# A change to a kernel

A Trainium2 kernel in raw Bass. Each change is traced through the code before it is run; then its result is given, and at the end why.

## The inputs

From the reference program:

~~~python
kernel_name = 'mk_gnn_resnorm_d2_gnn_r8_f3c02a'
~~~

The reference program's inputs, by name, type and shape:

~~~text
x: float32 [1250, 768]
src: int32 [40000]
dst: int32 [40000]
edge_type_3: int32 [40000]
node_type_3: int32 [1250]
L0_gnn_W_fc: float32 [64, 64]
L0_gnn_attn_l: float32 [12, 64]
L0_gnn_attn_r: float32 [12, 64]
L0_gnn_W_res: float32 [64, 64]
L1_gnn_node_emb: float32 [3, 128]
L1_gnn_w_rel1: float32 [3, 896, 896]
L1_gnn_w_root1: float32 [896, 896]
L1_gnn_b1: float32 [896]
L1_gnn_w_rel2: float32 [3, 896, 768]
L1_gnn_w_root2: float32 [896, 768]
L1_gnn_b2: float32 [768]
L1_gnn_w_rel3: float32 [3, 768, 768]
L1_gnn_w_root3: float32 [768, 768]
L1_gnn_b3: float32 [768]
~~~

## The kernel

This version passes the check below. Parts that the changes do not touch are left out, as marked.

~~~python
import itertools
from contextlib import ExitStack
import concourse.bass as bass
from concourse import mybir
ALU = mybir.AluOpType
ACT = mybir.ActivationFunctionType
AX = mybir.AxisListType
F32 = mybir.dt.float32
F32R = mybir.dt.float32r
BF16 = mybir.dt.bfloat16
FP16 = mybir.dt.float16
I32 = mybir.dt.int32
U16 = mybir.dt.uint16
N = 1250
T = 125
NT = N // T
E = 40000
CH = 125
NCH = E // CH
CG = 4
REM_R = 4
LANES = 128
NRUN = NCH // CG
EQ = 4
EJ = NCH // EQ
R = 3
WD = 25
NW = N // WD
WT = T // WD
KEY = R * WD
BANK = NT // 2
MAGIC = 12582912.0
EXACT = 4096.0
WITHIN = "the kernel's own arithmetic keeps 0 <= lo < hi <= NRUN: hi = max(last + 1, 1), lo <= hi - 1"
H = 12
HH = H // 2
HD = 64
# ... lines 38 to 42 left out
NOEDGE = 1e30
A1_K = 2 * H
ROWS = [(0, 418), (418, 416), (834, 416)]
def count_matrices(nc, io, dram, csum, nbr, a1_high, a1_low, a2_col, a_rows, under, stored, proj_out, rows_out, ident):
    stage, csf, xs, xT, res, iota_key, row, rowp, num = under
    with ExitStack() as ctx:
        sb = lambda name, shape, dt: ctx.enter_context(nc.sbuf_tensor(name, shape, dt))
        ps = lambda name, shape, dt: ctx.enter_context(nc.psum_tensor(name, shape, dt))
        sem = lambda name: ctx.enter_context(nc.semaphore(name))
# ... lines 52 to 63 left out
        wst = sb("window_start", [NW, 2], F32)
        hit = sb("hits", [NW, 3, NRUN], F32)
        rng = sb("ranges", [NW, 4], F32)
# ... lines 67 to 84 left out
        row_in = sem("row_in"); rem_ready = sem("rem_ready"); consts = sem("consts"); dv = sem("dv")
        rng_ready = sem("rng_ready")
# ... lines 87 to 97 left out
        def tile_staged(eng, tt, b):
            eng.wait_ge(evac[0], (tt * WT + (3, WT)[b]) * 2)
            eng.wait_ge(evac[1], (tt * WT + (2, WT)[b]) * 2)
        def run_range(eng, w):
            both = nc.s_assert_within(eng.value_load(tab[0:1, bass.ds(w, 1)]), 0, NRUN * 128 + NRUN,
                                      skip_runtime_bounds_check_because=WITHIN)
            return (nc.s_assert_within(eng.snap(both >> 7), 0, NRUN - 1, skip_runtime_bounds_check_because=WITHIN),
                    nc.s_assert_within(eng.snap(both & 127), 1, NRUN, skip_runtime_bounds_check_because=WITHIN))
        block = ctx.enter_context(nc.Block())
        @block.sync
        def _(sp):
            for n, name in enumerate(("src", "dst", "edge_type_3")):
                sp.dma_start(raw[:, n], io[name].rearrange("(q j p) -> j q p", q=EQ, j=EJ)).then_inc(raw_in, 16)
            for b in range(2):
                sp.dma_start(wfc2[:, b], io["L0_gnn_W_fc"]).then_inc(w_in, 16)
                sp.dma_start(wres2[:, b], io["L0_gnn_W_res"]).then_inc(w_in, 16)
            sp.dma_start(attn[0:H, :], io["L0_gnn_attn_l"]).then_inc(w_in, 16)
            sp.dma_start(attn[H:2 * H, :], io["L0_gnn_attn_r"]).then_inc(w_in, 16)
            sp.dma_start(xs[:], io["x"][0:T, :]).then_inc(x_in, 16)
            sp.wait_ge(ends_ready, 2)
            with nc.allow_non_contiguous_dma(reason="640 numbers"):
                sp.dma_start(dram["ends"].rearrange("m (q j) -> j m q", q=EQ), ends[:]).then_inc(ends_out, 16)
            sp.wait_ge(ends_out, 16)
            for m in range(2):
                sp.dma_start(row[:, m], dram["ends"][m:m + 1, :].to_broadcast([NW, NCH])).then_inc(row_in, 16)
# ... lines 123 to 129 stand in the diff
                    sp.dma_start(xs[:], io["x"][bass.ds((g + 1) * T, T), :]).then_inc(x_in, 16)
                sp.wait_ge(proj_kept, g * 5 + 5)
                sp.dma_start(dram["res"][bass.ds(g * T, T), :], res[:].rearrange("p m f -> p (m f)")).then_inc(proj_out, 16)
# ... lines 133 to 149 stand in the diff
            counted = dict(allow_small_or_imprecise_dtypes=True)
            nc.gpsimd.memset(u[:], 0.0).then_inc(cleared, 1)
            nc.gpsimd.memset(wresT[:], 0.0).then_inc(cleared, 1)
            nc.gpsimd.iota(iota_rem[:], [[1, T], [0, CG]], channel_multiplier=0, **counted).then_inc(consts, 1)
            nc.gpsimd.iota(iota_key[:], [[R * N, NT], [N, R], [1, WD]], channel_multiplier=0, **counted).then_inc(consts, 1)
            nc.gpsimd.iota(minus_w[:], [[-WD, NW]], channel_multiplier=0, **counted).then_inc(consts, 1)
            nc.gpsimd.iota(num[:, 0], [[1, NRUN]], base=1, channel_multiplier=0, **counted).then_inc(consts, 1)
            nc.gpsimd.iota(num[:, 1], [[-1, NRUN]], base=NRUN, channel_multiplier=0, **counted).then_inc(consts, 1)
            nc.gpsimd.iota(wst[:], [[WD - 1, 2]], channel_multiplier=WD, **counted).then_inc(consts, 1)
            nc.gpsimd.memset(oh_rem[:, :, T + 1:LANES, :], 0.0).then_inc(consts, 1)
            nc.gpsimd.memset(oh_rem[:, :, T:T + 1, :], 1.0).then_inc(consts, 1)
            nc.gpsimd.memset(nob[:], NOEDGE).then_inc(consts, 1)
            nc.gpsimd.memset(zero[:], 0.0).then_inc(consts, 1)
            for g in range(NT):
                pool.wait_ge(proj_kept, 5 * g + 5)
                if g:
                    pool.wait_ge(rows_out, 32 * g)
# ... lines 167 to 170 left out
        def _(dve):
# ... lines 172 to 174 left out
            nc.vector.tensor_scalar(stile[:], flt[:, 0], float((1 - T) / 2), 1.0 / T, ALU.add, ALU.mult).then_inc(magic, 1)
# ... lines 176 to 180 left out
            nc.vector.scalar_tensor_tensor(out=rem[:], in0=stile[:], scalar=-float(T), in1=flt[:, 0],
                                           op0=ALU.mult, op1=ALU.add).then_inc(keyed, 1)
            nc.vector.scalar_tensor_tensor(out=key[:], in0=stile[:], scalar=float(R), in1=flt[:, 2],
                                           op0=ALU.mult, op1=ALU.add).then_inc(magic, 1)
            dve.wait_ge(magic, 4)
            nc.vector.scalar_tensor_tensor(out=key[:], in0=key[:], scalar=float(N), in1=flt[:, 1],
                                           op0=ALU.mult, op1=ALU.add).then_inc(keyed, 1)
            nc.vector.tensor_reduce(ends[:, 0], flt[:, 1], AX.X, ALU.min).then_inc(ends_ready, 1)
            nc.vector.tensor_reduce(ends[:, 1], flt[:, 1], AX.X, ALU.max).then_inc(ends_ready, 1)
# ... lines 190 to 204 left out
                dve.wait_ge(turned, m + 1)
                nc.vector.tensor_copy(edge[:, m], tp[0:CH, m, 0:NCH]).then_inc(edges_ready, 1)
# ... lines 207 to 241 stand in the diff
            dve.wait_ge(edges_ready, 2)
            items = [dve.alloc_register(f"items_dve{p}") for p in range(2)]
            for p in range(2):
                dve.reg_mov(items[p], 0)
            def one_hots(tt, i):
                w, p = tt * (2 * WT) + i, i % 2
                with dve.Fori(*run_range(dve, w)) as q:
                    n = dve.snap(items[p])
                    for b in range(CG):
                        dve.wait_ge(oh_used[p][b], n)
                        c = q * CG + b
                        nc.vector.tensor_scalar(oh_key[:, p, b], iota_key[:].rearrange("e s r d -> e (s r d)"),
                                                edge[:, 1, bass.ds(c, 1)], minus_w[:, bass.ds(w, 1)],
                                                ALU.subtract, ALU.is_equal).then_inc(oh_ready[p][b], 1)
                    dve.reg_add(items[p], items[p], 1)
            def add_counts(tt, b):
                tile_staged(dve, tt, b)
# ... lines 259 to 261 left out
                nc.vector.tensor_tensor(csf[:], stage[0:T, b, 0], stage[0:T, b, 1], ALU.add).then_inc(half, 1)
                dve.wait_ge(half, g + 1)
                nc.vector.tensor_tensor(csf[:], csf[:], stage[0:T, b, 2], ALU.add).then_inc(summed, 1)
            def tile(tt, b, before=None):
                for i in range(WT):
                    one_hots(tt, b * WT + i)
                    if i == 1 and before:
                        add_counts(*before)
# ... lines 270 to 292 left out
            def tile(tt, b):
                g = tt * 2 + b
                act.wait_ge(stored[b], tt * (16 * (R + 1)))
                if not (isinstance(g, int) and g == 0):
                    act.wait_ge(summed, g - 1)
                for i in range(WT):
                    w = b * WT + i
                    act.wait_ge(win_full[w % 2], tt * WT + w // 2 + 1)
                    for m in range(2):
                        nc.scalar.copy(
                            stage[:, b, :, m * BANK:(m + 1) * BANK, i * WD:(i + 1) * WD],
                            win[0:T + 1, w % 2, m, 0:BANK * KEY].rearrange("p (s r d) -> p r s d", s=BANK, r=R)
                        ).then_inc(evac[w % 2], 1)
                    if i == 0:
                        keep_turned(g)
                    if i == 2:
                        keep_products(g)
# ... lines 310 to 328 left out
        def _(pe):
            pe.wait_ge(keyed, 2)
            for m, ed in enumerate((rem[:], key[:])):
                for q in range(EQ):
                    ins = nc.tensor.transpose(tp[0:CH, m, q * EJ:(q + 1) * EJ], ed[:, q], ident[0:EJ, 0:EJ])
# ... lines 334 to 351 left out
            def window(tt, w):
# ... lines 353 to 358 left out
                with pe.Fori(lo, hi) as q:
                    n = pe.snap(items[p])
                    for b in range(CG):
                        pe.wait_ge(oh_ready[p][b], n + 1)
                        for m in range(2):
                            ins = nc.tensor.matmul(win[:, p, m, 0:BANK * KEY], oh_rem[:, bass.ds(q, 1), :, b].rearrange("e q s -> e (q s)"),
# ... lines 365 to 369 left out
            def turn_x(g):
# ... lines 371 to 374 left out
                for k in range(KX):
                    ins = nc.tensor.transpose(tp[:, k // 3, (k % 3) * T:(k % 3 + 1) * T],
# ... lines 377 to 383 left out
            def scores(g):
                for k in range(KX):
                    nc.tensor.matmul(sc[0:T, 0, 0:2 * H], xT[:, k // 3, k % 3], u[:, k], start=k == 0, stop=k == KX - 1)
                for k in range(KX):
                    ins = nc.tensor.matmul(sc[0:H, 1, 0:T], u[:, k, 0:H], xT[:, k // 3, k % 3],
                                           start=k == 0, stop=k == KX - 1)
                ins.then_inc(proj_done, 1)
            def turn_sum(tt, b, last=False):
# ... lines 392 to 395 left out
                for s in range(NT):
                    ins = nc.tensor.transpose(tp[0:T, s // 4, (s % 4) * T:(s % 4 + 1) * T], csf[:, s],
                                              ident[0:T, 0:T])
                ins.then_inc(turned_c, 1)
            def tile(tt, b):
                g = tt * 2 + b
                for i in range(WT):
                    window(tt, b * WT + i)
                    if i == 0:
                        turn_x(g)
                    if i == 1:
                        residual(g)
                        scores(g)
# ... lines 409 to 417 left out
def identity(nc, ident):
    with nc.semaphore("id_zero") as id_zero, nc.semaphore("id_done") as id_done, nc.Block() as block:
        @block.gpsimd
        def _(pool):
            nc.gpsimd.memset(ident[:], 0.0).then_inc(id_zero, 1)
            pool.wait_ge(id_zero, 1)
            nc.gpsimd.affine_select(out=ident[:], in_=ident[:], compare_op=ALU.not_equal, fill=1.0, base=0,
# ... lines 425 to 435 stand in the diff
    with ExitStack() as ctx:
        sb = lambda name, shape, dt: ctx.enter_context(nc.sbuf_tensor(name, shape, dt))
        ps = lambda name, shape, dt: ctx.enter_context(nc.psum_tensor(name, shape, dt))
        sem = lambda name: ctx.enter_context(nc.semaphore(name))
        pw = sb("pw", [T, 3, N], F32)
        lowb = sb("low_spread", [T, 2, N], F32)
        junk = sb("junk", [T, 2, N], BF16)
        wfc = sb("wfc", [HD, HD], F32)
        wfcT = sb("wfcT", [HD + 1, HD + 1], F32)
        tops = sb("tops", [T, NU], F32)
        steps = sb("bias_steps", [T, 7, NT], F32)
        lows_of = sb("low_cols", [T, 2, 3, NT], F32)
        pick = sb("pick_rows", [128, H + 1], F32R)
        row = sb("low_rows", [3 * NT, T], F32)
        den = sb("den", [T, 2, NT // 2], F32)
        rden = sb("rden", [T, 2, NT // 2], F32)
        nt = sb("nt", [T, NT], I32)
        ntf = sb("ntf", [T, NT], F32)
# ... lines 454 to 463 stand in the diff
        a1, r1 = spreads[0:T, 0:N], spreads[0:T, N:2 * N]
        pc = ps("head_sums", [128, 3 * 512], F32)
        po = pc[0:HD + 1]
        pd = pc[:, 0:512]
        turned_low = pc[0:3 * NT, N:N + T]
        turned_emb = spreads[:, 384:384 + R]
        sums = spreads[0:T, 0:1024].rearrange("p (m c) -> p m c", m=2)[:, :, 0:NT // 2 * (HD + 1)].rearrange(
            "p m (t f) -> p m t f", f=HD + 1)
        small_in = sem("small_in"); picked = sem("picked"); deg_in = sem("deg_in"); emb_turned = sem("emb_turned"); emb_kept = sem("emb_kept"); wfc_in = sem("wfc_in"); x_in = [sem(f"x_in{b}") for b in range(2)]
        res_in = sem("res_in")
        low_out = sem("low_out"); low_in = [sem(f"low_in{b}") for b in range(2)]
        r1_in = [sem(f"r1_in{b}") for b in range(2)]; r1_set = sem("r1_set"); widened = sem("widened"); zed = sem("zed")
# ... lines 476 to 482 stand in the diff
        o_kept = sem("o_kept"); o_turned = sem("o_turned"); denned = sem("denned"); shared = sem("shared")
        res_added = sem("res_added")
        block = ctx.enter_context(nc.Block())
        @block.sync
        def _(sp):
            def load_x(h):
                if h >= 2:
                    sp.wait_ge(x_in[h % 2], 16 * (h // 2))
                sp.dma_start(x[:, :, h, 0:HD], io["x"][:, h * HD:(h + 1) * HD].rearrange("(t p) f -> p t f", p=T)
                             ).then_inc(x_in[h % 2], 16)
            def spread_low(h):
                sp.wait_ge(low_kept, h + 1)
                sp.dma_start(dram["low"][h].rearrange("m (t p) -> (m t) p", p=T), row[:]).then_inc(low_out, 16)
# ... lines 496 to 498 left out
                sp.dma_start(a_rows[rows_of(h), :], dram["low"][h, 0:2]).then_inc(r1_in[h % 2], 16)
                if h >= 2:
                    sp.wait_ge(zed, (h - 1) * NT)
# ... lines 502 to 527 stand in the diff
        def _(pool):
            counted = dict(allow_small_or_imprecise_dtypes=True)
            nc.gpsimd.tensor_tensor(pick[0:A1_K, 0:H], ident[0:A1_K, 0:H], ident[0:A1_K, H:2 * H], ALU.add).then_inc(picked, 1)
            nc.gpsimd.tensor_scalar(pick[0:66, H:H + 1], ident[0:66, 0:1], 0.0, 1.0, ALU.mult, ALU.add).then_inc(picked, 1)
# ... lines 532 to 535 left out
            def lows(h):
                a2, at, n = a2_col[:, :, h], [steps[:, j] for j in range(7)], h * 8
                pool.wait_ge(maxed, (h + 1) * NT)
                pool.wait_ge(low_ready, 3 * h)
                nc.gpsimd.tensor_tensor(at[0], tops[:, h * NT:(h + 1) * NT], a2, ALU.add).then_inc(bias_step, 1)
                nc.gpsimd.tensor_scalar(at[5], a2, SLOPE, None, ALU.mult).then_inc(bias_step, 1)
                pool.wait_ge(bias_step, n + 1)
                nc.gpsimd.tensor_scalar(at[1], at[0], 0.0, 1.0 - SLOPE, ALU.max, ALU.mult).then_inc(bias_step, 1)
                nc.gpsimd.tensor_scalar(at[2], at[0], SLOPE, None, ALU.mult).then_inc(bias_step, 1)
                pool.wait_ge(bias_step, n + 4)
                nc.gpsimd.tensor_tensor(at[3], at[1], at[2], ALU.add).then_inc(bias_step, 1)
                nc.gpsimd.tensor_scalar(at[4], at[0], -GONE, None, ALU.is_gt).then_inc(bias_step, 1)
                pool.wait_ge(bias_step, n + 6)
                nc.gpsimd.tensor_tensor(at[3], at[3], at[4], ALU.mult).then_inc(bias_step, 1)
# ... lines 550 to 556 left out
                nc.gpsimd.tensor_copy(high.bitcast(F32R), at[6]).then_inc(low_ready, 1)
                pool.wait_ge(low_ready, 3 * h + 2)
# ... lines 559 to 571 stand in the diff
                    pool.wait_ge(res_in, 16)
                at = res[:, :, h * HD:(h + 1) * HD]
                nc.gpsimd.tensor_tensor(at, share.rearrange("p m t f -> p (m t) f"), at, ALU.add).then_inc(res_added, 1)
            def kinds_and_zeros():
                pool.wait_ge(maxed, NU)
# ... lines 577 to 581 left out
                nc.gpsimd.memset(emb_cols[:], 0.0).then_inc(kinds, 1)
                pool.wait_ge(kinds, 4)
                nc.gpsimd.memset(hot_rows[64:TY].bitcast(F32), 0.0).then_inc(kinds, 1)
# ... lines 585 to 587 left out
            for u in range(NU):
# ... lines 589 to 592 left out
                if s == 3 and h >= 2:
                    add(h - 2)
                if s == 5 and h == H - 2:
                    kinds_and_zeros()
            add(H - 2)
            add(H - 1)
        @block.scalar
        def _(act):
# ... lines 601 to 611 stand in the diff
                nc.scalar.copy(row[:], turned_low).then_inc(low_kept, 1)
            def keep_sums(h):
                act.wait_ge(summed, (h + 1) * NT)
# ... lines 615 to 626 stand in the diff
                h, s = divmod(u, NT)
                if u + 1 < NU:
                    bend(u + 1)
                exponent(u)
                if s == 2 and h:
                    keep_sums(h - 1)
                    if h + 1 < H:
                        keep_low(h + 1)
            keep_sums(H - 1)
        @block.vector
        def _(dve):
            def degrees():
                dve.wait_ge(deg_in, 16)
                nc.vector.tensor_reduce(deg, part.rearrange("q s d -> q d s"), AX.X, ALU.add).then_inc(dc, 1)
                dve.wait_ge(dc, 1)
                nc.vector.tensor_reduce(top_col[:], deg, AX.X, ALU.max).then_inc(most_in, 1)
# ... lines 643 to 655 stand in the diff
                nc.vector.tensor_copy(ntf[:], nt[:]).then_inc(dc, 1)
                nc.vector.tensor_copy(kinds_at, kinds_at.bitcast(I32)).then_inc(dc, 1)
                dve.wait_ge(dc, 4)
                nc.vector.tensor_tensor(hot[:], kind[:, :, 0:TY],
                                        ntf[:, :, None].to_broadcast([T, NT, TY]), ALU.is_equal)
                nc.vector.tensor_scalar(hot_rows[0:64], kinds_at, kind_col[:], None, ALU.is_equal)
            def emb_columns():
                dve.wait_ge(emb_turned, 1)
                for c in range(3):
                    nc.vector.tensor_copy(emb_cols[:, c * 32:c * 32 + R], turned_emb).then_inc(emb_kept, 1)
            def best(u):
                h, t = divmod(u, NT)
# ... lines 668 to 685 stand in the diff
                nc.vector.tensor_scalar(den[:], sums[:, :, :, HD], 1e-30, None, ALU.max).then_inc(denned, 1)
                dve.wait_ge(denned, 2 * h + 1)
                nc.vector.reciprocal(rden[:], den[:]).then_inc(denned, 1)
                dve.wait_ge(denned, 2 * h + 2)
                dve.wait_ge(res_added, h)
                nc.vector.tensor_tensor(share, sums[:, :, :, 0:HD],
                                        rden[:, :, :, None].to_broadcast([T, 2, NT // 2, HD]), ALU.mult).then_inc(shared, 1)
            for t in range(NT):
                best(t)
# ... lines 695 to 730 stand in the diff
                    ins = nc.tensor.matmul(r1[:, o:o + w], pick[at, H:H + 1].to_broadcast([2, T]),
                                           a_rows[at, o:o + w].bitcast(F32R), start=True, stop=True)
                ins.then_inc(r1_set, 1)
            def turn_low(h):
                pe.wait_ge(low_ready, 3 * h + 3)
                pe.wait_ge(low_kept, h)
                nc.tensor.transpose(turned_low, lows_of[:, h % 2].rearrange("p m t -> p (m t)"), ident[0:T, 0:T]).then_inc(low_turned, 1)
            def gather(u):
                h, s = divmod(u, NT)
                pe.wait_ge(weighed, u + 1)
                if s == 0:
                    pe.wait_ge(x_in[h % 2], 16 * (h // 2 + 1))
                    if h == 0:
                        pe.wait_ge(ones, 1)
                    pe.wait_ge(o_kept, h)
# ... lines 746 to 752 stand in the diff
            def turn_sums(h):
                pe.wait_ge(o_kept, h + 1)
                pe.wait_ge(maxed, min(h + 4, H) * NT)
                pe.wait_ge(shared, h)
                for t in range(NT):
                    ins = nc.tensor.matmul(sums[:, t // 5, t % 5], oT[:, t], wfcT[:], start=True, stop=True)
                ins.then_inc(o_turned, 1)
            pe.wait_ge(picked, 2)
            pe.wait_ge(rows_out, 32 * NT)
            spread(0)
            pe.wait_ge(wfc_in, 16)
# ... lines 764 to 771 stand in the diff
            for u in range(NU):
                h, s = divmod(u, NT)
# ... lines 774 to 782 left out
                if h == H - 1 and s == 3:
                    pe.wait_ge(small_in, 48)
                    pe.wait_ge(shared, H - 2)
                    nc.tensor.transpose(turned_emb, emb, ident[0:R, 0:R]).then_inc(emb_turned, 1)
# ... lines 787 to 790 left out
WIDE = max(w for _, w in ROWS)
TY = 64 + R
WS = 3
PA = 7
# ... lines 795 to 804 left out
STEPS = []
# ... lines 806 to 825 left out
LAST = STEPS[-1]
# ... lines 827 to 837 left out
def rgcn_layers(nc, io, dram, out, ident, accT, back, emb_w, g_hi, g_lo, gs, bias, hot, hot_rows, emb_cols, many,
# ... lines 839 to 841 left out
    with ExitStack() as ctx:
        sem = lambda name: ctx.enter_context(nc.semaphore(name))
        sb = lambda name, shape: ctx.enter_context(nc.sbuf_tensor(name, shape, F32))
        pb = ctx.enter_context(nc.psum_tensor("banks", [128, 8, 512], F32))
# ... lines 846 to 931 left out
        def _(pe):
            def aggregate(s, exact):
# ... lines 934 to 946 left out
                for j, (a, b) in enumerate(pairs):
                    if not exact:
                        a, b = f32(a), f32(b)
                    ins = nc.tensor.matmul(pb[0:rows, PA, 0:s.w], a, b, start=j == 0, stop=j == len(pairs) - 1)
                ins.then_inc(agg_done, 1)
            def product(s, between):
# ... lines 953 to 958 left out
                for m in range(s.mt):
# ... lines 960 to 975 left out
                    for j, (a, b) in enumerate(parts):
                        ins = nc.tensor.matmul(pb[:, m, 0:s.w], a, b, start=s.first and j == 0,
                                               stop=s.last and j == len(parts) - 1)
                ins.then_inc(prod_done, 1)
            def embed():
                pe.wait_ge(emb_in, 16 * (R + 1))
                half = D1 // 2
                for q in range(R + 1):
                    for c in range(2):
                        ins = nc.tensor.matmul(pb[0:TY, 2 * q + c, 0:half], emb_cols[:],
                                               emb_raw[:, q, c * half:(c + 1) * half], start=True, stop=True)
                ins.then_inc(emb_done, 1)
            def turn_x1(t, c):
# ... lines 989 to 995 left out
                for j in range(3):
                    ins = nc.tensor.transpose(pb[:, bank, j * T:(j + 1) * T], x1[t % 3][:, (3 * c + j) * 128:(3 * c + j + 1) * 128],
                                              ident[0:T, 0:T])
                ins.then_inc(xt_turned, 1)
            def turn_h(n, t):
                kt = STEPS[HEADS_OF[n]].kt
                for c in range(2):
# ... lines 1003 to 1007 left out
                    for j, k in enumerate(range(4 * c, min(kt, 4 * c + 4))):
                        ins = nc.tensor.transpose(pb[0:T, 6 + c, j * 128:(j + 1) * 128], accT[:, k, t * T:(t + 1) * T], ident[:])
                    ins.then_inc(h_turned, 1)
            def turn_back(c, half):
# ... lines 1012 to 1023 left out
                for j in range(3):
                    k = 3 * half + j
                    ins = nc.tensor.transpose(pb[0:w, bank, j * 128:(j + 1) * 128], accT[:, k, o:o + w], ident[:])
                ins.then_inc(back_turned, 1)
            def program(exact):
# ... lines 1029 to 1032 left out
                for s in STEPS:
                    more = STEPS[s.i + 1] if s is not LAST else None
# ... lines 1035 to 1156 left out
        def _(dve):
# ... lines 1158 to 1198 left out
            def scale(s):
# ... lines 1200 to 1292 left out
def build(nc, io, out):
    dram = {name: nc.dram_tensor("s_" + name, list(shape), F32, kind="Internal").ap() for name, shape in {
        "ends": (2, NCH), "ct": (R, N, N), "deg": (NT, R * NT * T), "x1": (N, D), "inv": (R, N),
        "res": (N, D), "low": (H, 3, N)}.items()}
    sb = nc.sbuf_tensor
    with ExitStack() as ctx:
        t = lambda name, shape, dt=F32: ctx.enter_context(sb(name, shape, dt))
        ident = t("ident", [128, 128])
        identity(nc, ident)
        with (sb("ct_stage", [T + 1, 2, R, NT, T], F32) as stage, sb("csum_f", [T, NT, T], F32) as csf, sb("x_tile", [T, D], F32) as xs,
# ... lines 1303 to 1305 left out
            under = stage, csf, xs, xT, res_tile, iota_key, row, rowp, num
        with sb("csum", [128, NT * N], F32) as c, sb("nbr", [128, NT * N], BF16) as m:
            csum, nbr = (a[0:T].rearrange("p (t n) -> p t n", t=NT) for a in (c, m))
# ... lines 1309 to 1313 left out
        hot = t("hot", [T, NT, TY], F32R)
        hot_rows = t("hot_rows", [TY, N], F32R)
        emb_cols = t("emb_cols", [128, TY])
        g_lo = t("g_lo", [128, 2, WIDE], F32R)
        gs = t("gs", [128, WIDE])
        inv = t("inv", [128, 2, WIDE])
        with sb("x1_tiles", [T, 2, D], F32) as x1_tiles, sb("bias_cols", [128, 3, KH], F32) as bias:
            pass
        a1_high = t("a1_high", [T, NT, H])
        a1_low = t("a1_low", [T, NT, H])
        a2_col = t("a2_col", [T, NT, H])
        a_rows = t("a_rows", [66, N])
        many = t("many", [1, 1], I32)
        stored = [ctx.enter_context(nc.semaphore(f"stored{b}")) for b in range(2)]
        proj_out = ctx.enter_context(nc.semaphore("proj_out"))
        rows_out = ctx.enter_context(nc.semaphore("rows_out"))
        with sb("under_y", [128, 26070], F32), sb("y", [T, YS, N], F32) as y:
            csum16 = y[:].rearrange("p u n -> p (u n)").bitcast(U16).rearrange("p (t n) -> p t n", t=NT)
        count_matrices(nc, io, dram, csum16, nbr, a1_high, a1_low, a2_col, a_rows, under, stored, proj_out, rows_out, ident)
        with sb("x", [T, NT, D1], F32) as x_place:
            share = x_place[:, :, D1 - HD:D1].rearrange("p (m t) f -> p m t f", m=2)
            x = x_place[:, :, 0:H * (HD + 1)].rearrange("p t (h f) -> p t h f", f=HD + 1)
        h_hi = t("h_hi", [T, NT, D1], F32R)
        with sb("res", [T, NT, D1], F32) as res_place:
# ... lines 1338 to 1344 stand in the diff
        ct1 = t("ct_in1", [T, NT, WIDE], F32R)
        rgcn_layers(nc, io, dram, out, ident, accT, back, emb_w, t("g_hi", [128, 2, WIDE], F32R), g_lo, gs, bias,
                    hot, hot_rows, emb_cols, many, x, res, h_hi, h_lo, (ct0, ct1), emb_raw,
                    w_hi, t("w_lo", [128, WS, D1], F32R), t("w_raw", [128, 2, D1]),
                    inv, x1_tiles)
# ... lines 1350 to 1352 left out
def kernel(**inputs):
# ... lines 1354 to 1358 left out
    io = {n: nc.dram_tensor(f"in_{n}_dram", arrays[f"in_{n}_dram"].shape,
                            mybir.dt.from_np(arrays[f"in_{n}_dram"].dtype), kind="ExternalInput").ap() for n in _INS}
    out = nc.dram_tensor("out_0_dram", (N, D), F32, kind="ExternalOutput").ap()
    build(nc, io, out)
    return run_bass_kernel_spmd(nc, [arrays], core_ids=[0]).results[0]["out_0_dram"]
~~~

## The check

Each version is built for the chip and then run in the instruction-level simulator with its race detector on. The run must end, and the outputs must be finite and agree with the reference within bounds. A version can fail by a data race, a semaphore race, a deadlock, NaN or inf, wrong values, a read of memory that it has not written, or a refusal by the build. The simulator fills memory that was never written with NaN and refuses most reads of bytes that still belong to an earlier tile.

## Change 1, to the kernel above

~~~diff
--- before.py
+++ after.py
@@ -123,7 +123,7 @@
             sp.wait_ge(rng_ready, 1)
             with nc.allow_non_contiguous_dma(reason="100 numbers"):
                 sp.dma_start(tabf[:], rng[:, 2:3]).then_inc(tab_in, 16)
-            def tile(tt, b, more=True):
+            def tile(tt, b, more=True, kept=0):
                 g = tt * 2 + b
                 if more:
                     sp.wait_ge(xt_turned, g + 1)
@@ -133,17 +133,19 @@
                 sp.wait_ge(rows_split, g * 2 + 2)
                 for m in range(2):
                     sp.dma_start(a_rows[m * H:(m + 1) * H, bass.ds(g * T, T)], splitrow[:, m]).then_inc(rows_out, 16)
-                tile_staged(sp, tt, b)
-                for r in range(R):
+                if kept < R:
+                    tile_staged(sp, tt, b)
+                for r in range(R - kept):
                     sp.dma_start(dram["ct"][r].rearrange("(s p) (u c d) -> p s u c d", p=T, c=2, d=T)[:, :, bass.ds(tt, 1), b].rearrange(
                         "p s u d -> p s (u d)"), stage[0:T, b, r]).then_inc(stored[b], 16)
-                sp.dma_start(dram["deg"][bass.ds(g, 1), :],
-                             stage[T:T + 1, b].rearrange("a r s d -> a (r s d)")).then_inc(stored[b], 16)
+                if not kept:
+                    sp.dma_start(dram["deg"][bass.ds(g, 1), :],
+                                 stage[T:T + 1, b].rearrange("a r s d -> a (r s d)")).then_inc(stored[b], 16)
             with sp.Fori(0, NT // 2 - 1) as tt:
                 tile(tt, 0)
                 tile(tt, 1)
-            tile(NT // 2 - 1, 0)
-            tile(NT // 2 - 1, 1, False)
+            tile(NT // 2 - 1, 0, kept=2)
+            tile(NT // 2 - 1, 1, more=False, kept=3)
             sp.wait_ge(rows_out, 32 * NT)
         @block.gpsimd
         def _(pool):
@@ -207,35 +209,38 @@
             nc.vector.tensor_copy(rem16[:], tp[0:CH, 0, 0:NCH]).then_inc(edges_ready, 1)
             dve.wait_ge(edges_ready, 3)
             dve.wait_ge(consts, 10)
+            def ranges():
+                dve.wait_ge(row_in, 32)
+                dve.wait_ge(consts, 10)
+                for m, op in enumerate((ALU.min, ALU.max)):
+                    nc.vector.tensor_reduce(rowp[:, m], row[:, m].rearrange("w (i c) -> w i c", c=CG), AX.X,
+                                            op).then_inc(dv, 1)
+                dve.wait_ge(dv, 2)
+                nc.vector.tensor_scalar(hit[:, 0], rowp[:, 0], wst[:, 1:2], None, ALU.is_le).then_inc(dv, 1)
+                dve.wait_ge(dv, 3)
+                nc.vector.scalar_tensor_tensor(out=hit[:, 0], in0=rowp[:, 1], scalar=wst[:, 0:1], in1=hit[:, 0],
+                                               op0=ALU.is_ge, op1=ALU.mult).then_inc(dv, 1)
+                dve.wait_ge(dv, 4)
+                for m in range(2):
+                    nc.vector.tensor_tensor(hit[:, 1 + m], hit[:, 0], num[:, m], ALU.mult).then_inc(dv, 1)
+                dve.wait_ge(dv, 6)
+                for m in range(2):
+                    nc.vector.tensor_reduce(rng[:, 2 + m:3 + m], hit[:, 1 + m], AX.X, ALU.max).then_inc(dv, 1)
+                dve.wait_ge(dv, 8)
+                nc.vector.tensor_scalar(rng[:, 1:2], rng[:, 2:3], 1.0, None, ALU.max).then_inc(dv, 1)
+                nc.vector.tensor_scalar(rng[:, 0:1], rng[:, 3:4], -1.0, float(NRUN), ALU.mult, ALU.add).then_inc(dv, 1)
+                dve.wait_ge(dv, 10)
+                nc.vector.scalar_tensor_tensor(out=rng[:, 0:1], in0=rng[:, 1:2], scalar=-1.0, in1=rng[:, 0:1],
+                                               op0=ALU.add, op1=ALU.min).then_inc(dv, 1)
+                dve.wait_ge(dv, 11)
+                nc.vector.scalar_tensor_tensor(out=rng[:, 2:3], in0=rng[:, 0:1], scalar=128.0, in1=rng[:, 1:2],
+                                               op0=ALU.mult, op1=ALU.add).then_inc(rng_ready, 1)
             for i in range(0, NRUN, REM_R):
                 nc.vector.tensor_tensor(oh_rem[:, i:i + REM_R, 0:T, :], iota_rem[:, None].to_broadcast([CH, REM_R, T, CG]),
                                         rem16[:, i * CG:(i + REM_R) * CG].rearrange("e (q c) -> e q c", c=CG)[:, :, None]
                                         .to_broadcast([CH, REM_R, T, CG]), ALU.is_equal).then_inc(rem_ready, 1)
-            dve.wait_ge(row_in, 32)
-            dve.wait_ge(consts, 10)
-            for m, op in enumerate((ALU.min, ALU.max)):
-                nc.vector.tensor_reduce(rowp[:, m], row[:, m].rearrange("w (i c) -> w i c", c=CG), AX.X,
-                                        op).then_inc(dv, 1)
-            dve.wait_ge(dv, 2)
-            nc.vector.tensor_scalar(hit[:, 0], rowp[:, 0], wst[:, 1:2], None, ALU.is_le).then_inc(dv, 1)
-            dve.wait_ge(dv, 3)
-            nc.vector.scalar_tensor_tensor(out=hit[:, 0], in0=rowp[:, 1], scalar=wst[:, 0:1], in1=hit[:, 0],
-                                           op0=ALU.is_ge, op1=ALU.mult).then_inc(dv, 1)
-            dve.wait_ge(dv, 4)
-            for m in range(2):
-                nc.vector.tensor_tensor(hit[:, 1 + m], hit[:, 0], num[:, m], ALU.mult).then_inc(dv, 1)
-            dve.wait_ge(dv, 6)
-            for m in range(2):
-                nc.vector.tensor_reduce(rng[:, 2 + m:3 + m], hit[:, 1 + m], AX.X, ALU.max).then_inc(dv, 1)
-            dve.wait_ge(dv, 8)
-            nc.vector.tensor_scalar(rng[:, 1:2], rng[:, 2:3], 1.0, None, ALU.max).then_inc(dv, 1)
-            nc.vector.tensor_scalar(rng[:, 0:1], rng[:, 3:4], -1.0, float(NRUN), ALU.mult, ALU.add).then_inc(dv, 1)
-            dve.wait_ge(dv, 10)
-            nc.vector.scalar_tensor_tensor(out=rng[:, 0:1], in0=rng[:, 1:2], scalar=-1.0, in1=rng[:, 0:1],
-                                           op0=ALU.add, op1=ALU.min).then_inc(dv, 1)
-            dve.wait_ge(dv, 11)
-            nc.vector.scalar_tensor_tensor(out=rng[:, 2:3], in0=rng[:, 0:1], scalar=128.0, in1=rng[:, 1:2],
-                                           op0=ALU.mult, op1=ALU.add).then_inc(rng_ready, 1)
+                if i == NRUN // 2:
+                    ranges()
             dve.wait_ge(tab_in, 16)
             nc.vector.tensor_copy(tab[:], tabf[:]).then_inc(tab_ready, 1)
             dve.wait_ge(tab_ready, 1)
@@ -425,11 +430,13 @@
                                     pattern=[[-1, 128]], channel_multiplier=1).then_inc(id_done, 1)
 NU = H * NT
 YS = 5
+Y_AT = [(u + 3) % YS for u in range(NU)]
+WIDENED = [6, 7, 8, 9, 0, 1, 2, 3, 4, 5]
 GONE = 1e25
 MAXIMA = [(), (), (0,), (1,), (2,), (3,), (4, 5), (6,), (7,), (8, 9)]
 SPANS = [(0, 512), (512, 512), (1024, N - 1024)]
 R1_SPANS = [(286, 512), (798, N - 798), (0, 286)]
-def attention(nc, io, dram, x, res, share, oT, cols, csum, csum16, nbr, y, stored, proj_out, rows_out, node, ident):
+def attention(nc, io, dram, stage, x, res, share, oT, cols, csum, csum16, nbr, y, stored, proj_out, rows_out, node, ident):
     a1_high, a1_low, a2_col, a_rows = cols
     rows_of = lambda h: slice(32 + 32 * (h % 2), 34 + 32 * (h % 2))
     hot, hot_rows, emb_cols, many = node
@@ -454,10 +461,11 @@
         over = nbr.rearrange("p t n -> p (t n)").bitcast(F32)
         kind = over[:, 0:NT * 96].rearrange("p (t k) -> p t k", t=NT)
         kinds_at = over[0:64, NT * 96:NT * 96 + N]
+        deg = over[0:NT * R, 2300:2300 + T]
+        top_row = over[0:1, 2430:2430 + NT * R]
         kind_col = sb("kind_col", [64, 1], F32)
         emb = lowb[0:R, 0, 0:128]
-        part = pw[0:NT * R, 2].rearrange("q (s d) -> q s d", s=NT)
-        deg = pw[0:NT * R, 1, 0:T]
+        part = junk[0:NT * R].rearrange("q b n -> q (b n)").bitcast(F32).rearrange("q (s d) -> q s d", s=NT)
         top_col = sb("top_col", [NT * R, 1], F32)
         top = sb("top", [1, 1], F32)
         spreads = ps("spreads", [128, 5 * 512], F32)
@@ -476,7 +484,7 @@
         kinds = sem("kinds"); ones = sem("x_ones"); a1_set = sem("a1_set")
         wfc_kept = sem("wfc_kept"); wfc_clear = sem("wfc_clear")
         dc = sem("dv_c0"); inv_ready = sem("inv_ready"); inv_out = sem("inv_out"); deg_turned = sem("deg_turned")
-        most_in = sem("most_in"); nodes_read = sem("nodes_read")
+        most_in = sem("most_in"); top_in = sem("top_in"); nodes_read = sem("nodes_read")
         maxed = sem("maxed"); bias_step = sem("bias_step"); low_ready = sem("low_ready"); low_turned = sem("low_turned")
         low_kept = sem("low_kept")
         bent = sem("bent"); raised = sem("raised"); weighed = sem("weighed"); summed = sem("summed_e")
@@ -502,26 +510,35 @@
                 sp.dma_start(lowb[:, h % 2], dram["low"][h, 2:3].to_broadcast([T, N])).then_inc(low_in[h % 2], 16)
             sp.dma_start(wfc[:], io["L0_gnn_W_fc"]).then_inc(wfc_in, 16)
             load_x(0)
-            for b in range(2):
-                sp.wait_ge(stored[b], 16 * (R + 1) * (NT // 2))
-            sp.wait_ge(proj_out, 16 * NT)
-            sp.dma_start(part, dram["deg"].rearrange("t (r s d) -> (t r) s d", r=R, s=NT)).then_inc(deg_in, 16)
+            for b, kept in ((0, 2), (1, 3)):
+                g = NT - 2 + b
+                for r in range(R - kept, R):
+                    sp.dma_start(dram["ct"][r].rearrange("(s p) d -> p s d", p=T)[:, :, g * T:(g + 1) * T],
+                                 stage[0:T, b, r]).then_inc(stored[b], 16)
+                sp.dma_start(dram["deg"][g:g + 1, :], stage[T:T + 1, b].rearrange("a r s d -> a (r s d)")).then_inc(stored[b], 16)
             with nc.allow_non_contiguous_dma(reason="1250 numbers"):
                 sp.dma_start(nt[:], io["node_type_3"].rearrange("(t p) -> p t", p=T)).then_inc(small_in, 16)
             load_x(1)
             spread_low(0)
-            sp.wait_ge(inv_ready, 1)
-            for t in range(NT):
-                sp.dma_start(dram["inv"][:, t * T:(t + 1) * T], deg[t * R:(t + 1) * R, :]).then_inc(inv_out, 16)
             spread_low(1)
+            sp.wait_ge(proj_out, 16 * NT)
             sp.dma_start(res, dram["res"].rearrange("(t p) f -> p t f", p=T)).then_inc(res_in, 16)
             for h in range(2, H):
                 load_x(h)
                 spread_low(h)
             sp.wait_ge(maxed, NU)
+            for b in range(2):
+                sp.wait_ge(stored[b], 16 * (R + 1) * (NT // 2))
+            sp.dma_start(part, dram["deg"].rearrange("t (r s d) -> (t r) s d", r=R, s=NT)).then_inc(deg_in, 16)
             sp.dma_start(kinds_at.bitcast(I32), io["node_type_3"].rearrange("(a n) -> a n", a=1).to_broadcast([64, N])).then_inc(small_in, 16)
             sp.wait_ge(zed, (H - 1) * NT)
             sp.dma_start(emb, io["L1_gnn_node_emb"]).then_inc(small_in, 16)
+            sp.wait_ge(inv_ready, 1)
+            for t in range(NT):
+                sp.dma_start(dram["inv"][:, t * T:(t + 1) * T], deg[t * R:(t + 1) * R, :]).then_inc(inv_out, 16)
+            sp.wait_ge(most_in, 1)
+            with nc.allow_non_contiguous_dma(reason="30 numbers"):
+                sp.dma_start(top_row, top_col[:]).then_inc(top_in, 16)
             sp.wait_ge(inv_out, 16 * NT)
             sp.wait_ge(res_in, 16)
         @block.gpsimd
@@ -559,13 +576,11 @@
                 nc.gpsimd.tensor_tensor(lows_of[:, h % 2, 1], at[6], high, ALU.subtract).then_inc(low_ready, 1)
             def weights(u):
                 pool.wait_ge(raised, u + 1)
-                if u == 0:
-                    pool.wait_ge(nodes_read, 2)
-                if u == 1:
-                    pool.wait_ge(inv_out, 16 * NT)
+                if u < NT:
+                    pool.wait_ge(widened, WIDENED.index(u) + 1)
                 if u >= 3:
                     pool.wait_ge(summed, u - 2)
-                nc.gpsimd.tensor_tensor(pw[:, u % 3], y[:, u % YS], csum[:, u % NT], ALU.mult).then_inc(weighed, 1)
+                nc.gpsimd.tensor_tensor(pw[:, u % 3], y[:, Y_AT[u]], csum[:, u % NT], ALU.mult).then_inc(weighed, 1)
             def add(h):
                 pool.wait_ge(shared, h + 1)
                 if h == 0:
@@ -601,11 +616,11 @@
             def bend(u):
                 h, s = divmod(u, NT)
                 act.wait_ge(zed, u + 1)
-                nc.scalar.activation(y[:, u % YS], y[:, u % YS], ACT.Relu, scale=-1.0,
+                nc.scalar.activation(y[:, Y_AT[u]], y[:, Y_AT[u]], ACT.Relu, scale=-1.0,
                                      bias=a1_low[:, s, h:h + 1]).then_inc(bent, 1)
             def exponent(u):
                 act.wait_ge(bent, u + 1)
-                nc.scalar.activation(y[:, u % YS], y[:, u % YS], ACT.Exp, scale=-1.0).then_inc(raised, 1)
+                nc.scalar.activation(y[:, Y_AT[u]], y[:, Y_AT[u]], ACT.Exp, scale=-1.0).then_inc(raised, 1)
             def keep_low(h):
                 act.wait_ge(low_turned, h + 1)
                 act.wait_ge(low_out, 16 * h)
@@ -615,12 +630,14 @@
                 act.wait_ge(low_turned, min(h + 3, H))
                 act.wait_ge(o_turned, h)
                 nc.scalar.copy(oT, po[:, 0:N].rearrange("p (t n) -> p t n", t=NT)).then_inc(o_kept, 1)
-            for b in range(2):
-                act.wait_ge(stored[b], 16 * (R + 1) * (NT // 2))
             act.wait_ge(proj_out, 16 * NT)
-            for t in range(NT):
+            for t in WIDENED:
+                if t == 0:
+                    act.wait_ge(stored[0], 16 * (R + 1) * (NT // 2))
+                if t == 3:
+                    act.wait_ge(stored[1], 16 * (R + 1) * (NT // 2))
+                    keep_low(0)
                 nc.scalar.copy(csum[:, t], csum16[:, t]).then_inc(widened, 1)
-            keep_low(0)
             keep_low(1)
             bend(0)
             for u in range(NU):
@@ -643,13 +660,16 @@
                 nc.vector.tensor_scalar(deg, deg, 1.0, None, ALU.max).then_inc(dc, 1)
                 dve.wait_ge(dc, 2)
                 nc.vector.reciprocal(deg, deg).then_inc(inv_ready, 1)
-                dve.wait_ge(deg_turned, 2)
-                nc.vector.tensor_reduce(top[:], pd[0:1, 0:NT * R], AX.X, ALU.max).then_inc(nodes_read, 1)
+            def most():
+                dve.wait_ge(top_in, 16)
+                nc.vector.tensor_reduce(top[:], top_row, AX.X, ALU.max).then_inc(nodes_read, 1)
+                dve.wait_ge(nodes_read, 1)
+                nc.vector.tensor_scalar(many[:], top[:], EXACT, None, ALU.is_gt).then_inc(nodes_read, 1)
+            def weight_turned():
+                dve.wait_ge(deg_turned, 1)
                 dve.wait_ge(wfc_clear, 1)
                 nc.vector.tensor_copy(wfcT[0:HD, 0:HD], pd[0:HD, 128:128 + HD]).then_inc(wfc_kept, 1)
                 nc.vector.memset(wfcT[HD:HD + 1, HD:HD + 1], 1.0).then_inc(wfc_kept, 1)
-                dve.wait_ge(nodes_read, 1)
-                nc.vector.tensor_scalar(many[:], top[:], EXACT, None, ALU.is_gt).then_inc(nodes_read, 1)
             def kind_tables():
                 dve.wait_ge(small_in, 48)
                 dve.wait_ge(kinds, 5)
@@ -668,18 +688,18 @@
                 dve.wait_ge(a1_set, h + 1)
                 if u >= 2:
                     dve.wait_ge(maxed, u - 1)
-                nc.vector.tensor_tensor_reduce(junk[:, u % 2], a1[:, 0:N], nbr[:, t], 1.0, -NOEDGE / 10,
+                nc.vector.tensor_tensor_reduce(junk[:, u % 2], a1 if h else r1, nbr[:, t], 1.0, -NOEDGE / 10,
                                                ALU.subtract, ALU.max, tops[:, u:u + 1]).then_inc(maxed, 1)
             def bend_low(u):
                 h, s = divmod(u, NT)
                 dve.wait_ge(r1_set, h + 1)
                 if s == 0:
                     dve.wait_ge(low_in[h % 2], 16 * (h // 2 + 1))
-                if u == 0:
-                    dve.wait_ge(widened, NT)
+                if u < YS:
+                    dve.wait_ge(widened, 2 * u + 2)
                 if u >= YS:
                     dve.wait_ge(weighed, u - YS + 1)
-                nc.vector.scalar_tensor_tensor(out=y[:, u % YS], in0=r1, scalar=a1_high[:, s, h:h + 1],
+                nc.vector.scalar_tensor_tensor(out=y[:, Y_AT[u]], in0=r1, scalar=a1_high[:, s, h:h + 1],
                                                in1=lowb[:, h % 2], op0=ALU.add, op1=ALU.max).then_inc(zed, 1)
             def divide(h):
                 dve.wait_ge(o_turned, h + 1)
@@ -695,36 +715,44 @@
             for t in range(NT):
                 best(NT + t)
                 if t == NT // 2:
-                    degrees()
+                    weight_turned()
             for h in range(H):
                 for s in range(NT):
                     bend_low(h * NT + s)
                     if h >= 2 and s == 1:
                         divide(h - 2)
+                    if h == H - 1 and s == 3:
+                        degrees()
                     if h + 2 < H:
                         for t in MAXIMA[s]:
                             best((h + 2) * NT + t)
             kind_tables()
             emb_columns()
+            most()
             divide(H - 2)
             divide(H - 1)
         @block.tensor
         def _(pe):
             def spread(h):
-                if h:
+                to = a1 if h else r1
+                if h >= 2:
                     pe.wait_ge(maxed, h * NT)
-                for i, (o, w) in enumerate(SPANS):
+                for i, (o, w) in enumerate(SPANS if h else R1_SPANS):
+                    if h == 1 and i == 2:
+                        pe.wait_ge(maxed, NT)
                     if h >= 2 and i == 2:
                         pe.wait_ge(zed, (h - 2) * NT + 3)
                     if h >= 4 and i == 0:
                         pe.wait_ge(shared, h - 3)
-                    ins = nc.tensor.matmul(a1[:, o:o + w], pick[0:A1_K, h:h + 1].to_broadcast([A1_K, T]),
+                    ins = nc.tensor.matmul(to[:, o:o + w], pick[0:A1_K, h:h + 1].to_broadcast([A1_K, T]),
                                            a_rows[0:A1_K, o:o + w].bitcast(F32R), start=True, stop=True)
                 ins.then_inc(a1_set, 1)
             def spread_r1(h):
                 at = rows_of(h)
                 pe.wait_ge(r1_in[h % 2], 16 * (h // 2 + 1))
                 pe.wait_ge(zed, h * NT)
+                if h == 0:
+                    pe.wait_ge(maxed, NT)
                 for o, w in R1_SPANS:
                     if o == 0:
                         pe.wait_ge(maxed, min(h + 2, H) * NT)
@@ -746,7 +774,6 @@
                     pe.wait_ge(low_kept, min(h + 2, H))
                     if h == 0:
                         pe.wait_ge(wfc_kept, 2)
-                        pe.wait_ge(nodes_read, 1)
                 for o, w in SPANS:
                     ins = nc.tensor.matmul(po[:, o:o + w], x[:, s, h], pw[:, u % 3, o:o + w], start=s == 0, stop=s == NT - 1)
                 ins.then_inc(summed, 1)
@@ -764,8 +791,6 @@
             nc.tensor.transpose(pd[0:HD, 128:128 + HD], wfc[:], ident[0:HD, 0:HD]).then_inc(deg_turned, 1)
             spread(1)
             turn_low(0)
-            pe.wait_ge(most_in, 1)
-            nc.tensor.transpose(pd[0:1, 0:NT * R], top_col[:], ident[0:NT * R, 0:NT * R]).then_inc(deg_turned, 1)
             spread_r1(0)
             turn_low(1)
             spread(2)
@@ -1338,7 +1363,7 @@
             res = res_place[:, :, 0:D]
             oT = res_place[0:HD + 1, :, D:D + T]
         h_lo = t("h_lo", [T, NT, D1], F32R)
-        attention(nc, io, dram, x, res, share, oT, (a1_high, a1_low, a2_col, a_rows), csum, csum16, nbr, y, stored, proj_out, rows_out, (hot, hot_rows, emb_cols, many), ident)
+        attention(nc, io, dram, under[0], x, res, share, oT, (a1_high, a1_low, a2_col, a_rows), csum, csum16, nbr, y, stored, proj_out, rows_out, (hot, hot_rows, emb_cols, many), ident)
         ct0 = t("ct_in0", [T, NT, WIDE], F32R)
         with sb("emb_raw", [128, R + 1, D1], F32) as emb_raw:
             pass
~~~

### Trace

1. Hunks in diff order.
   - Sync, count phase: `tile` takes `kept`. The last two tiles keep back stores of `stage` to `ct`/`deg`; semaphores `stored[b]`, `evac`.
   - Vector, count phase: the range code becomes `ranges()`, called at `i == NRUN // 2`; semaphores `dv`, `rng_ready`, `row_in`.
   - Constants `Y_AT`, `WIDENED`; `attention` gains `stage`.
   - `deg` and `top_row` go to `over` (the bytes of `nbr`), `part` to `junk`; new semaphore `top_in`.
   - Sync, attention: kept stores issued first; `deg` load, `inv` stores and a top-row DMA come late.
   - Pool: per-tile `widened` waits, `Y_AT`.
   - Scalar: `Y_AT`, the order `WIDENED`, `stored` waits inside the loop, `keep_low(0)` inside it.
   - Vector: `degrees` split into `degrees`, `weight_turned`, `most`; head 0 of `best` reads `r1`.
   - Tensor: `spread(0)` writes `r1`; the `top_col` transpose and its waits go.
   - Build: `under[0]` is passed.

2. Are the stores complete and each made once? For b=0, tiles tt=0..3 give 4 increments of 16 each, 256. tt=4 with kept=2 stores r=0 only (272), and the attention loop stores r=1, r=2 and deg: 320. For b=1: 256, none in the count phase, then r=0,1,2 and deg: 320. Waits ask `16 * (R + 1) * (NT // 2)` = 320, the total, so no other set of increments can meet them. In the count phase scalar waits `tt * 64`, at most 256, which is met before any kept store. Counts agree.

3. Addressing of the kept stores. The old view takes column u*250 + c*125; with u=4, c=b this is 1000 or 1125. The new one takes g*T with g=8+b: 1000 or 1125. Both sides are [125, 10, 125]. The `deg` row is g, with shape [1, 3750] on both sides.

4. Who orders the scalar writes into `stage` before these reads, now that `tile_staged(sp, 4, 1)` is gone? The reads sit in a later `nc.Block()`. `identity` ends with `.then_inc(id_done, 1)` and no wait follows in it, yet `ident` is read by the next block, so the passing program already relies on the block end to order engine writes. The evacuations are engine instructions, covered likewise.

5. What overwrites `stage` meanwhile? `ct_stage` and `csum` are each the first allocation after `ident`, so they share a base. `stage` is 2*3*10*125*4 = 30000 bytes; b=0 is bytes 0..15000, b=1 is 15000..30000. A float `csum` tile is 5000 bytes: tiles 0-2 lie on b=0, tiles 3-5 on b=1, tiles 6-9 beyond. Scalar widens 6,7,8,9 first, then `if t == 0` waits for stored[0], `if t == 3` for stored[1]. Bytes beyond 30000 held csf, xs, xT, res and the rest of `under`; the only DMA reading there late is the res store, covered by `act.wait_ge(proj_out, 16 * NT)`. Row 125 lies outside `a[0:T]`.

6. Does `y` overwrite unread `csum16`? A y slot is 5000 bytes, two uint16 tiles. u=0 goes to slot 3 (tiles 6,7), needing widened 2. u=1: slot 4, tiles 8,9, needs 4. u=2: slot 0, tiles 0,1, needs 6. u=4: slot 2, tiles 4,5, needs 10. `2 * u + 2` gives each. For u=5 the slot is 3 again, guarded by `weighed` 1, which is u=0 finished. Pool needs its own tile: weights(0) waits 5 and tile 0 is fifth; weights(5) waits 10; weights(6) waits 1 after stronger ones. Scalar and pool both use `Y_AT[u]`.

7. PSUM. `spread(0)` into `r1` begins at column 1250. Span 286 lands at 1536 (bank 3), 798 at 2048 (bank 4, 452 wide), 0 at 1250 (bank 2, 286 wide). None crosses a bank. `spread(1)` writes banks 0 and 1 while vector reads `r1` in banks 2-4; its third span, in bank 2, waits `maxed` 10. `best(10)` waits a1_set 2, so vector does not read a1 early. `spread_r1(0)` waits maxed 10 before banks 3 and 4, and maxed 20 before bank 2, where best(10..19) still read a1. `spread(2)` waits maxed 20. No two engines meet on a bank.

8. `pd`: the weight transpose gives deg_turned 1 and `weight_turned` waits 1. `gather(0)` keeps `wfc_kept` 2 before writing the same bank of `pc`. The dropped `nodes_read` wait guarded a read of `pd` that no longer exists.

9. Could the start-up deadlock? `keep_low(0)` is now before widening tile 3. It needs low_turned 1: `turn_low(0)`, after `spread(1)`, needs low_ready 3, from pool after maxed 10. best(0..9) need only `spread(0)`. stored reaches 320 because sync issues the kept stores before its first long wait. `turn_low(1)` needs low_kept 1; `spread_r1(0)` needs r1_in, from spread_low(0), from low_kept 1. best(15) leads to `weight_turned`, whose transpose precedes `spread(1)`. bend_low(0) needs widened 2 only. Pool's and sync's left-out lines are not judged.

10. The tail. Sync waits maxed 120 before loading `part` into `junk`, so all writers of `junk` and readers of `nbr` are done. `part`: 2500 bf16 are 1250 floats, viewed [30, 10, 125]. In `over` (6250 floats): kind 0..960, kinds_at 960..2210, deg 2300..2425, top_row 2430..2460; disjoint. All bests are issued by h=9, before vector stops for deg_in at h=11, s=3, so maxed 120 is reachable. spread_low(11) is already past, since bend_low(110) waited for its low_in. No cycle.

11. `most` waits top_in. Sync waits emb's zed 110, inv_ready, then most_in 1, all raised by u=113. Tensor's `small_in` 48 needs nt, kinds_at and emb, none of which depends on tensor's later work. `top_row` [1,30] from `top_col` [30,1] has the form of `tabf[:]` from `rng[:, 2:3]` and stays in SBUF. `top_col` is reduced from raw degrees before the clamp and reciprocal. `dc` still counts 1, 2, then 4. Sync waits inv_out before the block ends.

12. `pw` slots no longer hold deg or part, so the `nodes_read` and `inv_out` waits on pool have nothing left to guard. The res load now has its `proj_out` wait directly before it.

13. `ranges()`: NRUN is 80, i steps by 4, and 40 is reached, so it runs once. row_in 32 depends on ends_ready, raised before the loop. Its `dv` counts to 11 are unchanged, and its buffers are apart from `oh_rem`.

14. Weighing: no fault was found. The riskiest new access is the kept store reading `stage[0:T, 1, r]` under scalar's widening into the same bytes; `act.wait_ge(stored[1], 16 * (R + 1) * (NT // 2))` at t == 3 closes it. What remains is risk in unprinted lines. The forecast is a pass.

Verdict before the run: it passes the check (chance of passing: 87 in 100).

### Result

The version passed the check. It also gave the right result on a Trainium2 chip.

## Why change 1 passed

A near version failed with a data race:

~~~text
RaceCondition: Single-core race (core 0)
WRITE(degrees) without proper synchronization with prior op WRITE(y) which is Activation instruction #456, but this WRITE is only synchronized with Activation instructions through #451.
Prior Instruction I-4602 : ACT Activation wait:S[zed]>=113 out=[dt.float32@y_set:[[6250, 125], [1, 1250]]] in=[dt.float32@y_set:[[6250, 125], [1, 1250]], dt.float32@a1_low_set+35:[[120, 125], [1, 1]], -1, 0] func=ActivationFunctionType.Relu  update:S[bent]++1
[cut]
~~~

From that version to this one:

~~~diff
--- before.py
+++ after.py
@@ -462,10 +462,10 @@
         kind = over[:, 0:NT * 96].rearrange("p (t k) -> p t k", t=NT)
         kinds_at = over[0:64, NT * 96:NT * 96 + N]
+        deg = over[0:NT * R, 2300:2300 + T]
+        top_row = over[0:1, 2430:2430 + NT * R]
         kind_col = sb("kind_col", [64, 1], F32)
         emb = lowb[0:R, 0, 0:128]
         part = junk[0:NT * R].rearrange("q b n -> q (b n)").bitcast(F32).rearrange("q (s d) -> q s d", s=NT)
-        deg = sb("degrees", [NT * R, T], F32)
         top_col = sb("top_col", [NT * R, 1], F32)
-        top_row = sb("top_row", [1, NT * R], F32)
         top = sb("top", [1, 1], F32)
         spreads = ps("spreads", [128, 5 * 512], F32)
@@ -539,5 +539,5 @@
             sp.wait_ge(most_in, 1)
             with nc.allow_non_contiguous_dma(reason="30 numbers"):
-                sp.dma_start(top_row[:], top_col[:]).then_inc(top_in, 16)
+                sp.dma_start(top_row, top_col[:]).then_inc(top_in, 16)
             sp.wait_ge(inv_out, 16 * NT)
             sp.wait_ge(res_in, 16)
@@ -655,13 +655,13 @@
             def degrees():
                 dve.wait_ge(deg_in, 16)
-                nc.vector.tensor_reduce(deg[:], part.rearrange("q s d -> q d s"), AX.X, ALU.add).then_inc(dc, 1)
+                nc.vector.tensor_reduce(deg, part.rearrange("q s d -> q d s"), AX.X, ALU.add).then_inc(dc, 1)
                 dve.wait_ge(dc, 1)
-                nc.vector.tensor_reduce(top_col[:], deg[:], AX.X, ALU.max).then_inc(most_in, 1)
-                nc.vector.tensor_scalar(deg[:], deg[:], 1.0, None, ALU.max).then_inc(dc, 1)
+                nc.vector.tensor_reduce(top_col[:], deg, AX.X, ALU.max).then_inc(most_in, 1)
+                nc.vector.tensor_scalar(deg, deg, 1.0, None, ALU.max).then_inc(dc, 1)
                 dve.wait_ge(dc, 2)
-                nc.vector.reciprocal(deg[:], deg[:]).then_inc(inv_ready, 1)
+                nc.vector.reciprocal(deg, deg).then_inc(inv_ready, 1)
             def most():
                 dve.wait_ge(top_in, 16)
-                nc.vector.tensor_reduce(top[:], top_row[:], AX.X, ALU.max).then_inc(nodes_read, 1)
+                nc.vector.tensor_reduce(top[:], top_row, AX.X, ALU.max).then_inc(nodes_read, 1)
                 dve.wait_ge(nodes_read, 1)
                 nc.vector.tensor_scalar(many[:], top[:], EXACT, None, ALU.is_gt).then_inc(nodes_read, 1)
~~~

The break came closest in placement. `sb("under_y", [128, 26070], F32), sb("y", ...)` fixes `y` above 26070 floats, 104280 bytes per partition, and then frees both, so the `sb` buffers of `attention` grow up towards `y` with nothing reserving it. The near version added `sb("degrees", [NT * R, T], F32)`, 500 bytes, and `top_row`, 120 bytes. The message pairs WRITE(degrees) with a Relu on `y_set`, so the two tensors share bytes.

The Relu waits zed 113, hence u=112, and `Y_AT[112]` is (112+3)%5 = 0, the lowest slot, where an overrun from below lands. `degrees()` is issued after `bend_low(113)`, whose `weighed` 109 wait proves u=108 finished, not u=112.

This version writes `deg = over[0:NT * R, 2300:2300 + T]`, bytes of `nbr`. Those are dead by then: `part` is loaded only after `sp.wait_ge(maxed, NU)`, and vector waits `deg_in`. Columns 2300..2425 and 2430..2460 miss `kind` and `kinds_at`, which end at 2210. The exact margin is unprinted, since `D1` is. The deciding rule, that overlapping tensors need ordered accesses, comes from code and message.

The trace in hindsight. The forecast was right, but only partly for this reason. Step 10 decided it: it showed `deg`, `top_row`, `kind` and `kinds_at` disjoint and `nbr` dead after maxed 120. It never asked why they sit in `over`, nor measured `attention`'s buffers against the reserved place of `y`. Step 14 ranked the kept store as riskiest; the near run points to placement instead.

Step 9's "bend_low(0) needs widened 2 only" holds only for its `widened` wait. It also waits `r1_set` 1 and `low_in`, which hang on `keep_low(0)`, issued after seven tiles are widened; no cycle follows. Recounted: stored 320, slots 3, 4, 0, R1 columns 1536, 2048 and 1250, degrees after u=113. Step 5 leaned on left-out allocation lines, and step 9 set left-out pool and sync lines aside. The pass settles both doubts for the simulator, and the right result on the chip agrees for the run made.

To carry over. When a change adds or moves a buffer in a kernel that pins a tensor's address by allocating and freeing a spacer, check whether the later allocations still end below that tensor, and, where bytes are reused instead, that their last reader is waited for.
